# A change to a kernel

A Trainium2 kernel in raw Bass. Each change is traced through the code before it is run; then its result is given, and at the end why.

## The kernel

This version passes the check below. Parts that the changes do not touch are left out, as marked.

~~~python
from contextlib import ExitStack
import numpy as np
import concourse.bass as bass
from concourse import mybir
P = 128
D = 64
NODES = 100000
EDGES = 50000
GE = 512
TU = GE // P
U = 3
AHEAD = 6
NG = -(-EDGES // GE)
EP = NG * GE
# ... lines 15 to 19 left out
TW = 68
# ... lines 21 to 42 left out
    at, out = 0, {}
# ... lines 44 to 52 left out
    def back(self, lag):
        return Step(self.n - lag, self.k + (self.s - lag) // self.u, (self.s - lag) % self.u, self.u)
    def on(self):
        return not isinstance(self.n, int) or 0 <= self.n < NG
# ... lines 57 to 63 left out
def wait(eng, sem, value, passed=None):
    if isinstance(value, int) and value <= 0:
        return
    eng.wait_ge(sem, value)
    if passed is not None and not isinstance(value, int):
        eng.sem_inc(passed, 1)
class Chain:
    def __init__(self, eng, sem, step, per):
        self.eng, self.sem, self.base, self.per, self.i = eng, sem, step.n * per, per, 0
    def link(self, ins):
        self.i += 1
        assert self.i <= self.per
        ins.then_inc(self.sem, 1)
        self.eng.wait_ge(self.sem, self.base + self.i)
    def put(self, ins):
        self.i += 1
        assert self.i <= self.per
        ins.then_inc(self.sem, 1)
    def join(self):
        self.eng.wait_ge(self.sem, self.base + self.i)
    def end(self):
        assert self.i == self.per, (self.i, self.per)
class Norm:
    def __init__(self, sb, sem, name, rows):
        self.rows = rows
        self.sum = sb(f"{name}_sum", [P, rows], F32)
        self.cent = sb(f"{name}_cent", [P, rows, D], F32)
        self.sq = sb(f"{name}_sq", [P, rows, D], F32)
        self.ss = sb(f"{name}_ss", [P, rows], F32)
        self.std = sb(f"{name}_std", [P, rows], F32)
        self.rstd = sb(f"{name}_rstd", [P, rows], F32)
        self.centered = sem(f"{name}_centered")
        self.squared = sem(f"{name}_squared")
        self.summed = sem(f"{name}_summed")
        self.rooted = sem(f"{name}_rooted")
        self.chain = sem(f"{name}_chain")
    def over(self, small):
        return small[:, :].unsqueeze(2).broadcast_to([P, self.rows, D])
    def total(self, v, x):
        return v.tensor_reduce(self.sum[:, :], x, AX, ALU.add)
    def shift(self, v, x):
        v.scalar_tensor_tensor(out=self.cent[:, :, :], in0=self.over(self.sum), scalar=-1.0 / D, in1=x,
                               op0=ALU.mult, op1=ALU.add).then_inc(self.centered, 1)
# ... lines 107 to 109 left out
    def square(self, a, st):
        a.wait_ge(self.centered, st.n + 1)
        wait(a, self.summed, st.n)
        a.activation(self.sq[:, :, :], self.cent[:, :, :], ACT.Square).then_inc(self.squared, 1)
# ... lines 114 to 119 left out
    def sumsq(self, v, st):
        v.wait_ge(self.squared, st.n + 1)
        v.tensor_reduce(self.ss[:, :], self.sq[:, :, :], AX, ALU.add).then_inc(self.summed, 1)
    def root(self, a, st, eps):
        a.wait_ge(self.summed, st.n + 1)
        a.activation(self.std[:, :], self.ss[:, :], ACT.Sqrt, bias=eps, scale=1.0 / D).then_inc(self.rooted, 1)
    def recip(self, v, c, st):
        v.wait_ge(self.rooted, st.n + 1)
        c.link(v.reciprocal(self.rstd[:, :], self.std[:, :]))
    def relu_to(self, v, out):
        return v.scalar_tensor_tensor(out=out, in0=self.cent[:, :, :], scalar=0.0, in1=self.over(self.rstd),
                                      op0=ALU.max, op1=ALU.mult)
class Small:
    def __init__(self, s, name, rows=RN):
        self.rows = rows
        self.sum, self.ss, self.std, self.rstd = [s.sb(f"{name}_{n}", [P, rows]) for n in ("sum", "ss", "std", "rstd")]
        self.sq = s.sb(f"{name}_sq", [P, rows, D])
        self.squared, self.summed, self.rooted, self.inverted = [
            s.sem(f"{name}_{n}") for n in ("squared", "summed", "rooted", "inverted")]
    def over(self, small):
        return small[:, :].unsqueeze(2).broadcast_to([P, self.rows, D])
    def square(self, a, cent, st):
        wait(a, self.summed, st.n)
        a.activation(self.sq[:, :, :], cent, ACT.Square).then_inc(self.squared, 1)
    def sumsq(self, v, st):
        v.wait_ge(self.squared, st.n + 1)
        wait(v, self.rooted, st.n)
        v.tensor_reduce(self.ss[:, :], self.sq[:, :, :], AX, ALU.add).then_inc(self.summed, 1)
    def root(self, a, st, eps):
        a.wait_ge(self.summed, st.n + 1)
        wait(a, self.inverted, st.n)
        a.activation(self.std[:, :], self.ss[:, :], ACT.Sqrt, bias=eps, scale=1.0 / D).then_inc(self.rooted, 1)
    def recip(self, v, st):
        v.wait_ge(self.rooted, st.n + 1)
        v.reciprocal(self.rstd[:, :], self.std[:, :]).then_inc(self.inverted, 1)
class Scope:
# ... lines 156 to 162 left out
    def sb(self, name, shape, dt=F32):
        return self.ctx.enter_context(self.nc.sbuf_tensor(f"{self.tag}_{name}", shape, dt))
    def ps(self, name, shape, dt=F32):
        return self.ctx.enter_context(self.nc.psum_tensor(f"{self.tag}_ps_{name}", shape, dt))
# ... lines 167 to 173 left out
def edge_rows(table, at, width=D):
    return table[bass.ds(at, GE), :].rearrange("(u p) f -> p u f", p=P)
# ... lines 176 to 189 left out
    e.VT = dram("vt", [D, EP])
    e.U1 = dram("u1", [2 * EP, D])
# ... lines 192 to 205 left out
        e.pe_passed, e.sp_passed, e.pool_passed = [keep.sem(f"{n}_passed") for n in ("pe", "sp", "pool")]
        e.cst = keep.sb("consts", [P, CONST_W])
        e.wts = keep.sb("weights", [P, WEIGHT_W])
        e.C = {n: e.cst[:, a:b] for n, (a, b) in CONST_AT.items()}
        e.W = {n: e.wts[:, a:b] for n, (a, b) in WEIGHT_AT.items()}
# ... lines 211 to 224 left out
        e.ptrs = keep.sb("ptrs", [P, CH, 2])
        e.has = keep.sb("has", [P, CH])
# ... lines 227 to 241 left out
def tables(nc, e, dst_row, chunk_id, edge_id, src_idx, dst_idx, node_type, consts, weights):
    UT = 9
    NB = -(-CH // P)
    with ExitStack() as ctx:
# ... lines 246 to 268 left out
        loaded, chain, turned, carried, stored, back = [s.sem(n) for n in
# ... lines 270 to 272 left out
        x_in, copied, typed, row_out = s.sems("x_in", UT), s.sem("copied"), s.sem("typed"), s.sems("row_out", UT)
        types_in, cleared = s.sem("types_in"), s.sem("cleared")
        with nc.Block() as block:
# ... lines 276 to 291 left out
            def _(sp):
# ... lines 293 to 300 left out
                def body(st):
                    if st.on():
                        wait(sp, copied, st.n - (UT - 1), e.sp_passed)
# ... lines 304 to 306 left out
            def _(act):
                act.wait_ge(weights_in, 16)
                act.activation(sig[0:D, :], e.W["skip"][0:D, :], ACT.Sigmoid).then_inc(sig_e, 1)
                def body(st):
                    if st.on():
                        act.wait_ge(copied, st.n + 1)
                        act.wait_ge(typed, st.n + 1)
# ... lines 314 to 318 left out
            def _(v):
# ... lines 320 to 322 left out
                def link(ins):
                    n[0] += 1
                    ins.then_inc(chain, 1)
                    v.wait_ge(chain, n[0])
# ... lines 327 to 333 left out
                v.wait_ge(turned, 1)
# ... lines 335 to 347 left out
                att = e.W["att"].rearrange("p (c m) -> p c m", c=4)
                pri = e.W["pri"].unsqueeze(2).broadcast_to([P, 4, D])
                link(v.tensor_tensor(att, att, pri, ALU.mult))
                link(v.tensor_scalar(e.W["att"], e.W["att"], 1.0 / 8.0, None, ALU.mult))
# ... lines 352 to 377 left out
                        link(v.scalar_tensor_tensor(out=total[:, :], in0=wide[:, :], scalar=e.C["ident"][:, third:third + 1],
                                                    in1=total[:, :], op0=ALU.mult, op1=ALU.add))
# ... lines 380 to 385 left out
                def body(st):
                    if st.on():
# ... lines 388 to 390 left out
                        v.tensor_copy(row[st.s][:, :, D], types[:, bass.ds(st.n * RN, RN)]).then_inc(typed, 1)
# ... lines 392 to 406 left out
            def _(pe):
                wait(pe, loaded, 80, e.pe_passed)
                wait(pe, local_done, 1, e.pe_passed)
                pe.transpose(pt[0:1, :], start[:, CH - 1:CH], e.C["ident"]).then_inc(turned, 1)
                wait(pe, row_done, 1, e.pe_passed)
                pe.matmul(pc[:, :], rows[0:1, 0:P], e.C["ones"][0:1, 0:1], start=True, stop=True).then_inc(carried, 1)
# ... lines 413 to 418 left out
class Dense:
# ... lines 420 to 424 left out
        one = lambda name: s.sb(f"d{name}", [P, RN, D])
# ... lines 426 to 428 left out
        self.hx, self.f1 = one("hx"), one("f1")
        self.h2t, self.h3t = s.sb("dh2t", [P, GE]), s.sb("dh3t", [P, GE])
        self.hid = s.sb("dhid", [P, 2, GE])
# ... lines 432 to 443 left out
    def on(self, b):
        return 0 <= b.n < self.count
# ... lines 446 to 449 left out
    def sync(self, sp, st):
        if self.on(st):
            wait(sp, self.x2_done, st.n - (U - 1), self.e.sp_passed)
            sp.dma_start(self.xin[st.s][:, :, :], node_rows(self.e.x, self.at(st))).then_inc(self.x_in[st.s], 16)
        b = st.back(2)
        if self.on(b):
            wait(sp, self.h2_done, b.n + 1, self.e.sp_passed)
            sp.dma_start(node_rows(self.e.U2, self.at(b) + EP), self.h2[b.s][:, :, :]).then_inc(self.h2_out[b.s], 16)
        b = st.back(4)
        if self.on(b):
            wait(sp, self.h3_done, b.n + 1, self.e.sp_passed)
            wait(sp, self.h3_rows, b.n + 1, self.e.sp_passed)
            sp.dma_start(node_rows(self.e.U3, self.at(b) + EP), self.h3[b.s][:, :, :]).then_inc(self.h3_out[b.s], 16)
        b = st.back(6)
        if self.on(b):
            wait(sp, self.x4_done, b.n + 1, self.e.sp_passed)
            sp.dma_start(node_rows(self.e.out, self.at(b)), self.x4[b.s][:, :, :]).then_inc(self.x4_out[b.s], 16)
    def sync_end(self, sp):
        for sems in (self.h2_out, self.h3_out, self.x4_out):
            for i in range(U):
                wait(sp, sems[i], 16 * len(range(i, self.count, U)), self.e.sp_passed)
    def vector(self, v, st, part):
        e, d, d1, f, f1, g = self.e, st, st.back(1), st.back(2), st.back(3), st.back(4)
        n2, n3, n4 = self.n2, self.n3, self.n4
        if part == 0:
# ... lines 475 to 488 left out
            if self.on(d):
                v.wait_ge(self.x2_done, d.n + 1)
                wait(v, self.c2_done, d.n)
                v.tensor_reduce(n2.sum[:, :], self.x2[d.s][:, :, :], AX, ALU.add).then_inc(self.total2, 1)
            if self.on(g):
                n4.sumsq(v, g)
        if part == 1:
# ... lines 496 to 501 left out
            if self.on(f):
# ... lines 503 to 505 left out
                wait(v, self.hx_done, f.n - (U - 1))
                v.tensor_tensor(self.x3[f.s][:, :, :], self.ps_m[:, :, 0, :], self.x2[f.s][:, :, :], ALU.add).then_inc(self.x3_done, 1)
            if self.on(g):
                wait(v, self.x4_done, g.n)
                v.tensor_tensor(self.hx[:, :, :], self.ps_h[:, :, 1, :], self.x3[g.s][:, :, :], ALU.add).then_inc(self.hx_done, 1)
        if part == 2:
# ... lines 512 to 515 left out
            if self.on(g):
                v.wait_ge(n4.inverted, g.n + 1)
                v.tensor_tensor(self.f1[:, :, :], self.ps_h[:, :, 0, :], n4.over(n4.rstd), ALU.mult).then_inc(self.f1_done, 1)
            if self.on(f):
                n3.sumsq(v, f)
        if part == 3:
            if self.on(g):
# ... lines 523 to 525 left out
                v.wait_ge(self.hx_done, g.n + 1)
                wait(v, self.x4_out[g.s], 16 * g.k)
                v.tensor_tensor(self.x4[g.s][:, :, :], self.f1[:, :, :], self.hx[:, :, :], ALU.add).then_inc(self.x4_done, 1)
    def scalar(self, a, st, part):
        e, d, f, g, d1, f1 = self.e, st, st.back(2), st.back(4), st.back(1), st.back(3)
        eps = e.C["eps"]
        def scale_rows(n, cent, h, b, out, done, rows):
            a.wait_ge(n.inverted, b.n + 1)
            wait(a, out[b.s], 16 * b.k)
            for j in range(rows):
                m = a.activation(h[b.s][:, j, :], cent[:, j, :], ACT.Relu, scale=n.rstd[:, j:j + 1])
            m.then_inc(done, 1)
        if part == 0:
            if self.on(d1):
                scale_rows(self.n2, self.c2[d1.s], self.h2, d1, self.h2_out, self.h2_done, RN)
            if self.on(g):
                a.wait_ge(self.h_ready, g.n + 1)
                self.n4.square(a, self.ps_h[:, :, 0, :], g)
            if self.on(f1):
                scale_rows(self.n3, self.c3[f1.n % 2], self.h3, f1, self.h3_out, self.h3_done, RN - self.ON_V)
        if part == 1:
            if self.on(d1):
                a.wait_ge(self.t2, d1.n + 1)
                a.copy(self.h2t[:, :], self.ps_t2[:, :]).then_inc(self.t2_kept, 1)
            if self.on(g):
                self.n4.root(a, g, eps)
            if self.on(d):
                a.wait_ge(self.c2_done, d.n + 1)
                self.n2.square(a, self.c2[d.s][:, :, :], d)
        if part == 2:
            if self.on(f1):
                a.wait_ge(self.t3, f1.n + 1)
                a.copy(self.h3t[:, :], self.ps_t3[:, :]).then_inc(self.t3_kept, 1)
            if self.on(f):
                a.wait_ge(self.c3_done, f.n + 1)
                self.n3.square(a, self.c3[f.n % 2][:, :, :], f)
            if self.on(d1):
                for half in range(2):
                    a.wait_ge(self.hid_ready, 2 * d1.n + half + 1)
                    a.activation(self.hid[:, half, :], self.ps_hid[half][:, :], ACT.Relu, bias=e.W["b0"]).then_inc(self.hid_kept, 1)
        if part == 3:
            if self.on(d):
                self.n2.root(a, d, eps)
            if self.on(f):
                self.n3.root(a, f, eps)
    def tensor(self, pe, st, part):
        e, m2, d, f = self.e, st.back(2), st.back(1), st.back(3)
        passed = e.pe_passed
        def turn(ps, rows):
            for c in range(4):
                m = pe.transpose(ps[:, c * P:(c + 1) * P], rows[:, 2 * c:2 * c + 2, :].rearrange("p a f -> p (a f)"),
                                 e.C["ident"])
            return m
        if part == 0:
            if self.on(m2):
# ... lines 581 to 583 left out
                for j in range(RN):
                    a, c = j % 2, j // 2
                    if j % 4 == 0:
                        pe.matmul(self.ps_m[:, j:j + 4, :, :], e.ones3[:, :], e.bias_m[:, :, :, :], start=True, stop=False,
                                  skip_group_check=True)
                    m = pe.matmul(self.ps_m[:, j, :, :], self.hid[:, a, c * P:(c + 1) * P], e.w1_pair[:, :, :],
                                  start=False, stop=(j % 4 == 3), skip_group_check=True)
# ... lines 591 to 601 left out
        if part == 2:
            if self.on(d):
                wait(pe, self.t2_kept, d.n + 1, passed)
                for half in range(2):
                    wait(pe, self.hid_kept, 2 * (d.n - 1) + half + 1, passed)
                    pe.matmul(self.ps_hid[half][:, :], e.W["w0"][64 * half:64 * half + 64, :],
                              self.h2t[64 * half:64 * half + 64, :], start=True, stop=True).then_inc(self.hid_ready, 1)
        if part == 3:
            if self.on(f):
                wait(pe, self.t3_kept, f.n + 1, passed)
                wait(pe, self.hx_done, f.n, passed)
                wait(pe, self.f1_done, f.n, passed)
                for bank in range(2):
                    pe.matmul(self.ps_h[:, 4 * bank:4 * bank + 4, :, :], e.ones3[:, :], e.bias_h[:, :, :, :],
                              start=True, stop=False, skip_group_check=True)
                    for c in (2 * bank, 2 * bank + 1):
                        m = pe.matmul(self.ps_h[:, 2 * c:2 * c + 2, :, :], self.h3t[:, c * P:(c + 1) * P],
                                      e.W["wf2"], start=False, stop=(c % 2 == 1), skip_group_check=True)
# ... lines 620 to 622 left out
def dense(nc, e, count):
    with ExitStack() as ctx:
# ... lines 625 to 629 left out
        xd = [s.sb(f"xd{i}", [P, TU, TW]) for i in range(XU)]
# ... lines 631 to 635 left out
        with nc.Block() as block:
            @block.gpsimd
            def _(pool):
                pairs = e.T0.rearrange("n (a b) -> (n a) b", b=2)
                PACE = 6
                for c in range(CH):
                    if c % PACE == 0:
                        wait(pool, den.x2_done, c // PACE, e.pool_passed)
                    if c % PACE == PACE // 2:
                        wait(pool, den.f1_done, c // PACE - 4)
                    pool.indirect_dma_start(pairs, bass.IndirectOffsetOnAxis(ap=e.scat_ptr[:, c:c + 1], axis=0),
                                            e.ptr_pay[:, c, :], None, bounds_check=NP * TW // 2 - 1,
                                            oob_is_err=False).then_inc(ptr_out, 16)
                wait(pool, ptr_out, 16 * CH, e.pool_passed)
                first = -(-CH // PACE)
                for k, b in enumerate(early):
                    i = k % XU
                    wait(pool, xd_out[i], 16 * (k // XU), e.pool_passed)
                    for u in range(TU):
# ... lines 655 to 660 left out
                        pool.indirect_dma_start(xd[i][:, u, :], None, e.T0,
                                                bass.IndirectOffsetOnAxis(ap=e.gather0[:, b, TU + u:TU + u + 1], axis=0),
                                                bounds_check=NP - 1, oob_is_err=False).then_inc(gathered[i], 16)
            @block.sync
            def _(sp):
                for n in range(count + 6):
                    den.sync(sp, den.step(n))
                    for k in stored_at(n):
                        i = k % XU
                        wait(sp, gathered[i], 16 * TU * (k // XU + 1), e.sp_passed)
                        sp.dma_start(edge_rows(e.XD, early[k] * GE, TW), xd[i][:, :, :]).then_inc(xd_out[i], 16)
                den.sync_end(sp)
                for i in range(XU):
                    wait(sp, xd_out[i], 16 * len(range(i, len(early), XU)), e.sp_passed)
            @block.vector
            def _(v):
                for n in range(den.steps()):
                    for part in range(den.PARTS):
                        den.vector(v, den.step(n), part)
            @block.scalar
            def _(a):
                for n in range(den.steps()):
                    for part in range(den.PARTS):
                        den.scalar(a, den.step(n), part)
            @block.tensor
            def _(pe):
                for n in range(den.steps()):
                    for part in range(den.PARTS):
                        den.tensor(pe, den.step(n), part)
def scores(nc, e):
    with ExitStack() as ctx:
        s = Scope(nc, ctx, "sc")
# ... lines 693 to 719 stand in the diff
        with nc.Block() as block:
            @block.gpsimd
            def _(pool):
# ... lines 723 to 729 stand in the diff
                                                bass.IndirectOffsetOnAxis(ap=e.gather0[:, b.n, u:u + 1], axis=0),
                                                bounds_check=NP - 1, oob_is_err=False).then_inc(gathered[i], 16)
                    if b.n in LATE:
                        wait(pool, type_kept, b.n - (U - 1), e.pool_passed)
                        wait(pool, xd_out[i], 16 * (late_of(b.n) - 1), e.pool_passed)
                        for u in range(TU):
                            pool.indirect_dma_start(xg[i][:, TU + u, :], None, e.T0,
                                                    bass.IndirectOffsetOnAxis(ap=e.gather0[:, b.n, TU + u:TU + u + 1], axis=0),
                                                    bounds_check=NP - 1, oob_is_err=False).then_inc(dst_in[i], 16)
                run_groups(pool, body, U, 0)
            @block.sync
            def _(sp):
                def body(st):
                    if st.on():
# ... lines 744 to 750 stand in the diff
                    b = st.back(1)
# ... lines 752 to 764 stand in the diff
                    wait(sp, rows_kept, 2 * b + 2, e.sp_passed)
                    for to, rows in ((e.logit, lrows), (e.dtype_row, trows)):
                        sp.dma_start(to[b * P * P:(b * P + n) * P].rearrange("(r p) -> r p", p=P), rows[0:n, b, :]).then_inc(l_out, 16)
                wait(sp, l_out, 32 * NB, e.sp_passed)
                for sems in (h_out, v_out):
                    for i in range(U):
                        wait(sp, sems[i], 16 * len(range(i, NG, U)), e.sp_passed)
                for i in range(U):
                    wait(sp, xd_out[i], 16 * len([b for b in LATE if b % U == i]), e.sp_passed)
            @block.vector
# ... lines 775 to 781 stand in the diff
                    if st.on():
                        v.wait_ge(gathered[st.s], 16 * TU * (st.k + 1))
                        if st.n in LATE:
                            v.wait_ge(dst_in[st.s], 16 * TU * late_of(st.n))
                        else:
                            v.wait_ge(xd_in[st.s], 16 * early_of(st.n))
                        c.put(nrm.total(v, xg[st.s][:, :, 0:D]))
                    if b.on():
                        v.wait_ge(q_ready, b.n + 1)
                        v.wait_ge(et_in[b.s], 16 * (b.k + 1))
                        wait(v, r_ready, b.n)
# ... lines 793 to 825 stand in the diff
            def _(a):
                def body(st):
                    d, b, g = st.back(1), st.back(2), st.back(4)
                    def keep(side):
                        a.wait_ge(turned, 2 * d.n + side + 1)
                        a.copy(ht[:, 2 * side:2 * side + 2, :], ps_t[:, 2 * side:2 * side + 2, :]).then_inc(ht_kept, 1)
                    if b.on():
# ... lines 833 to 846 stand in the diff
                        for u in range(TU):
# ... lines 848 to 855 stand in the diff
                    n = min(P, CH - b * P)
                    a.copy(lrows[0:n, b, :], ps_t[0:n, b, 0:P]).then_inc(rows_kept, 1)
                    a.copy(trows[0:n, b, :], ps_t[0:n, b, P:2 * P]).then_inc(rows_kept, 1)
            @block.tensor
            def _(pe):
# ... lines 861 to 899 stand in the diff
                for b in range(NB):
                    n = min(P, CH - b * P)
                    pe.transpose(ps_t[0:n, b, 0:P], lmajor[:, b * P:b * P + n], e.C["ident"])
                    m = pe.transpose(ps_t[0:n, b, P:2 * P], tmajor[:, b * P:b * P + n], e.C["ident"])
                m.then_inc(l_turned, 1)
def softmax(nc, e):
    with ExitStack() as ctx:
        s = Scope(nc, ctx, "sm")
        lg, a1, a2, a3, a4, m = [s.sb(n, [P, CH]) for n in ("lg", "a1", "a2", "a3", "a4", "m")]
        ones = s.sb("ones", [P, CH])
        ends = s.sb("ends", [1, 2, P])
        srcs = s.sb("srcs", [P, NG, TU])
        carried = s.sb("carried", [1, P + 1])
        carry = s.sb("carry", [P, 1])
        eid = s.sb("eid", [P, CH], I32)
        eidf = s.sb("eidf", [P, CH])
        ps_a, ps_b, ps_c = s.ps("a", [1, P]), s.ps("b", [1, P]), s.ps("c", [P, 1])
        loaded, stored, chain, p_ready, iot = s.sem("loaded"), s.sem("stored"), s.sem("chain"), s.sem("pr"), s.sem("iot")
        local, turned, row_done, back, alpha_done = [s.sem(n) for n in ("local", "turned", "row", "back", "alpha")]
        max_done = s.sem("maxd")
        with nc.Block() as block:
            @block.sync
            def _(sp):
                sp.dma_start(lg[:, :], e.logit.rearrange("(p j) -> p j", j=CH)).then_inc(loaded, 16)
                wait(sp, alpha_done, 1, e.sp_passed)
                sp.dma_start(e.alpha.rearrange("(p j) -> p j", j=CH), a1[:, :]).then_inc(stored, 16)
                wait(sp, stored, 16, e.sp_passed)
# ... lines 927 to 934 left out
            def _(pe):
                for i in range(4):
# ... lines 937 to 940 left out
                    pe.transpose(ps_a[:, :], val[:, col:col + 1], e.C["ident"])
                    pe.transpose(ps_b[:, :], pre[:, col:col + 1], e.C["ident"]).then_inc(turned, 1)
                    wait(pe, row_done, i + 1, e.pe_passed)
                    row = carried[0:1, 0:P] if i % 2 == 0 else carried[0:1, 1:P + 1]
                    pe.matmul(ps_c[:, :], row, e.C["ones"][0:1, 0:1], start=True, stop=True).then_inc(back, 1)
            @block.vector
            def _(v):
                n = [0]
                def link(ins):
                    n[0] += 1
                    ins.then_inc(chain, 1)
                    v.wait_ge(chain, n[0])
                def seg_scan(i, val, pre, x, is_max):
                    rev = slice(None, None, -1 if i % 2 else 1)
# ... lines 955 to 961 left out
                    v.wait_ge(turned, i + 1)
# ... lines 963 to 994 left out
                link(v.reciprocal(a1[:, :], a1[:, :]))
# ... lines 996 to 998 left out
                last, frst = e.ptrs[:, :, 0], e.ptrs[:, :, 1]
# ... lines 1000 to 1006 left out
                choose(e.idx1, last, eidf[:, :], EP)
                choose(e.idxsd, frst, eidf[:, :], 0)
                link(v.tensor_copy(srcs[:, :, :], e.gather0[:, :, 0:TU]))
                choose(e.idx2, last, srcs[:, :, :].rearrange("p a b -> p (a b)"), EP)
def attend(nc, e):
    with ExitStack() as ctx:
# ... lines 1013 to 1016 left out
        xd = slots("xd", [P, TU, TW])
# ... lines 1018 to 1021 left out
        hx = slots("hx", [P, TU, 2 * D])
        xh = slots("xh", [P, GE])
        ps_m = [s.ps(f"m{i}", [P, GE]) for i in range(U)]
        ps_y = [s.ps(f"y{i}", [P, TU, D]) for i in range(2)]
        ps_t = s.ps("t", [P, GE])
        nrm = s.norm("n", TU)
        v_in, et_in, al_in, same_in, dty_in, xd_in, h_out, xh_out = [
            s.sems(n) for n in ("v", "et", "al", "sa", "dt", "xd", "ho", "xho")]
        vx_done, m_ready, am_done, agg_done, aggx_done, y_ready, x1_kept, h_done, turned, kept = [
            s.sem(n) for n in ("vx", "mr", "am", "ag", "agx", "yr", "x1", "h", "tu", "kept")]
        with nc.Block() as block:
            @block.sync
            def _(sp):
                def body(st):
                    i, at = st.s, st.n * GE
                    if st.on():
                        wait(sp, vx_done, st.n - (U - 1), e.sp_passed)
                        for half in range(2):
                            sp.dma_start(vin[i][half * D:(half + 1) * D, :], e.VT[:, bass.ds(at, GE)]).then_inc(v_in[i], 16)
                        sp.dma_start(et[i][:, :], over_parts(e.etype_row, at, P)).then_inc(et_in[i], 16)
                    b = st.back(1)
                    if b.on():
                        wait(sp, aggx_done, b.n - (U - 1), e.sp_passed)
# ... lines 1045 to 1047 left out
                        wait(sp, y_ready, b.n - (U - 1), e.sp_passed)
                        sp.dma_start(xd[b.s][:, :, :], edge_rows(e.XD, b.n * GE, TW)).then_inc(xd_in[b.s], 16)
                run_groups(sp, body, U, 1)
            @block.vector
            def _(v):
                def body(st):
# ... lines 1054 to 1061 left out
                    if g.on():
                        v.wait_ge(y_ready, g.n + 1)
                        nrm.total(v, ps_y[g.n % 2][:, :, :]).then_inc(nrm.chain, 1)
# ... lines 1065 to 1069 left out
                    if g.on():
                        v.wait_ge(nrm.chain, 2 * g.n + 1)
                        v.wait_ge(x1_kept, g.n + 1)
                        wait(v, h_done, g.n)
# ... lines 1074 to 1089 left out
                    if g.on():
                        v.wait_ge(nrm.rooted, g.n + 1)
                        v.reciprocal(nrm.rstd[:, :], nrm.std[:, :]).then_inc(nrm.chain, 1)
# ... lines 1093 to 1103 left out
            def _(a):
                def body(st):
                    g, t = st.back(4), st.back(5)
                    if g.on():
                        i = g.s
                        a.wait_ge(y_ready, g.n + 1)
                        a.wait_ge(nrm.chain, 2 * g.n + 1)
                        wait(a, turned, g.n - (U - 1))
                        wait(a, h_out[i], 16 * g.k)
                        a.copy(hx[i][:, :, D:2 * D], ps_y[g.n % 2][:, :, :]).then_inc(x1_kept, 1)
                    if t.on():
                        a.wait_ge(turned, t.n + 1)
                        wait(a, xh_out[t.s], 16 * t.k)
                        a.copy(xh[t.s][:, :], ps_t[:, :]).then_inc(kept, 1)
                    if g.on():
                        nrm.sum_squares(a, g)
                    if t.on():
                        a.wait_ge(kept, t.n + 1)
                        a.dma_start(e.XH1[:, bass.ds(t.n * GE, GE)], xh[t.s][:, :]).then_inc(xh_out[t.s], 16)
                    if g.on():
                        nrm.root(a, g, e.C["eps"])
                        a.wait_ge(nrm.chain, 2 * g.n + 2)
                        for u in range(TU):
                            m = a.activation(hx[i][:, u, 0:D], nrm.cent[:, u, :], ACT.Relu, scale=nrm.rstd[:, u:u + 1])
                        m.then_inc(h_done, 1)
                        a.wait_ge(h_done, g.n + 1)
                        a.dma_start(edge_rows(e.U1, g.n * GE), hx[i][:, :, 0:D]).then_inc(h_out[i], 16)
                run_groups(a, body, U, 5)
                for sems in (h_out, xh_out):
# ... lines 1133 to 1135 left out
            def _(pe):
                def body(st):
                    d, f, t = st.back(1), st.back(3), st.back(5)
                    if t.on():
                        wait(pe, h_done, t.n + 1, e.pe_passed)
# ... lines 1141 to 1143 left out
                        m.then_inc(turned, 1)
                    if f.on():
                        ps = ps_y[f.n % 2]
                        wait(pe, aggx_done, f.n + 1, e.pe_passed)
                        wait(pe, xd_in[f.s], 16 * (f.k + 1), e.pe_passed)
                        wait(pe, nrm.centered, f.n - 1, e.pe_passed)
# ... lines 1150 to 1170 left out
def difference(nc, e):
    with ExitStack() as ctx:
# ... lines 1173 to 1177 left out
        prod = [s.sb(f"prod{i}", [D, GE]) for i in range(U)]
# ... lines 1179 to 1184 left out
        scale = s.sb("scale", [P, 1])
        ps_t = [s.ps(f"t{i}", [D, GE]) for i in range(U)]
        ps_p, ps_l, ps_b = s.ps("p", [P, TU, D]), s.ps("l", [D, GE]), s.ps("b", [P, TU, D])
# ... lines 1188 to 1190 left out
        turned, last_done, hb_done, prod_done, diff_done, sd_done = [
            s.sem(n) for n in ("tu", "ld", "hb", "pd", "dd", "sdd")]
        p_ready, c_kept, b_ready, b_kept, sq1, sq2 = [s.sem(n) for n in ("pr", "ck", "br", "bk", "sq1", "sq2")]
        cleared, fin, tot_done, n_ready, gate_done, rooted, clip_done = [
            s.sem(n) for n in ("clr", "fin", "td", "nr", "gd", "rt", "cl")]
        pos = lambda st: st.n * -1 + (NG - 1)
        with nc.Block() as block:
            @block.gpsimd
            def _(pool):
                def body(st):
                    wait(pool, turned, st.n - (AHEAD - 1), e.pool_passed)
                    wait(pool, sq1, st.n - (AHEAD - 1), e.pool_passed)
# ... lines 1203 to 1205 left out
            def _(sp):
                def body(st):
                    if st.on():
                        i, at = st.s, pos(st) * GE
                        wait(sp, sd_done, st.n - (U - 1), e.sp_passed)
                        sp.dma_start(hd[i][:, :], e.XH1[0:D, bass.ds(at, GE)]).then_inc(hd_in[i], 16)
                        sp.dma_start(same[i][:, :], over_parts(e.same_next, at, D)).then_inc(same_in[i], 16)
                    b = st.back(4)
                    if b.on():
                        wait(sp, b_kept, b.n + 1, e.sp_passed)
                        sp.dma_start(edge_rows(e.SD, pos(b) * GE), sdr[b.s][:, :, :]).then_inc(sd_out[b.s], 16)
                run_groups(sp, body, U, 4)
                for i in range(U):
                    wait(sp, sd_out[i], 16 * len(range(i, NG, U)), e.sp_passed)
            @block.vector
            def _(v):
                v.memset(nacc[D:P, :, :], 0.0).then_inc(cleared, 1)
                def body(st):
                    b = st.back(1)
                    if b.on():
                        v.wait_ge(turned, b.n + 1)
                        v.wait_ge(hb_done, b.n + 1)
                        wait(v, p_ready, b.n - (U - 1))
                        v.tensor_tensor(prod[b.s][:, :], ps_t[b.s][:, :], hb[b.s][:, :], ALU.mult).then_inc(prod_done, 1)
# ... lines 1230 to 1236 left out
                    if b.on():
                        v.wait_ge(prod_done, b.n + 1)
                        v.tensor_tensor(ps_t[b.s][:, :], ps_t[b.s][:, :], hb[b.s][:, :], ALU.subtract).then_inc(diff_done, 1)
# ... lines 1240 to 1254 left out
                def link(ins):
                    n[0] += 1
                    ins.then_inc(fin, 1)
                    v.wait_ge(fin, n[0])
# ... lines 1259 to 1261 left out
                v.wait_ge(rooted, 1)
# ... lines 1263 to 1271 left out
            def _(a):
                def body(st):
                    b = st.back(2)
                    if st.on():
# ... lines 1276 to 1278 left out
                        a.activation(junk_s[:, :, :], hs[r.s][:, :, :], ACT.Square,
                                     accum_out=nacc[:, 0, bass.ds(st.n, 1)]).then_inc(sq1, 1)
                    if b.on():
                        a.wait_ge(b_ready, b.n + 1)
                        wait(a, sd_out[b.s], 16 * b.k)
                        a.copy(sdr[b.s][:, :, :], ps_b[:, :, :]).then_inc(b_kept, 1)
# ... lines 1285 to 1329 left out
def propagate(nc, e):
    with ExitStack() as ctx:
# ... lines 1332 to 1340 left out
        ps_t, ps_x = [s.ps(f"t{i}", [D, GE]) for i in range(U)], [s.ps(f"x{i}", [P, TU, D]) for i in range(U)]
        ps_f = s.ps("f", [D, GE])
        nrm = s.norm("n", TU)
        gathered = s.sems("g", AHEAD)
        same_in, x1_in, x2_out, h2_out = [s.sems(n) for n in ("sa", "x1", "x2", "h2")]
        gm_done, turned, agg_done, f_ready, relu_done, x2_done, x_ready, h_done = [
# ... lines 1347 to 1452 left out
def mlp(nc, e):
    with ExitStack() as ctx:
# ... lines 1455 to 1461 left out
        hid = s.sb("hid", [P, GE])
        x3 = [s.sb(f"x3{i}", [D, GE]) for i in range(U)]
        hx = [s.sb(f"hx{i}", [P, TU, 2 * D]) for i in range(U)]
        xh = [s.sb(f"xh{i}", [P, GE]) for i in range(U)]
        ps_t = [s.ps(f"t{i}", [D, GE]) for i in range(U)]
# ... lines 1467 to 1469 left out
        nrm = s.norm("n", TU)
        gathered = s.sems("g", AHEAD)
        own_in, same_in, x2_in, h_out, xh_out = [s.sems(n) for n in ("own", "sa", "x2", "ho", "xo")]
        t_ready, o_ready, agg_done, hh_done, h1_ready, hid_done, h2_ready, x3_done = [
            s.sem(n) for n in ("tr", "or", "ag", "hh", "h1", "hid", "h2", "x3")]
        x_ready, x_kept, h_done, hx_turned, kept, last_done = [s.sem(n) for n in ("xr", "xk", "hd", "ht", "kp", "ld")]
# ... lines 1476 to 1603 left out
def heads(nc, e):
    with ExitStack() as ctx:
# ... lines 1606 to 1610 left out
        ht = s.sb("ht", [D, GE])
        qt = [s.sb(f"qt{i}", [D, GE]) for i in range(U)]
        vt = [s.sb(f"vt{i}", [D, GE]) for i in range(U)]
        prod = s.sb("prod", [D, GE])
# ... lines 1615 to 1624 left out
        ps_t, ps_q, ps_k, ps_v, ps_s = s.ps("t", [D, GE]), s.ps("q", [D, GE]), s.ps("k", [D, GE]), s.ps("v", [D, GE]), s.ps("s", [P, GE])
        ps_h = [s.ps(f"h{i}", [P, TU, 2 * D]) for i in range(U)]
        nrm = s.norm("n", TU)
# ... lines 1628 to 1819 left out
        at = WEIGHT_AT[name][0] + col
# ... lines 1821 to 1825 left out
    for half in range(2):
# ... lines 1827 to 1839 left out
    for half in range(2):
        put("w0", i["L2_gnn_W0"], half * D)
        for copy in range(2):
# ... lines 1843 to 1853 left out
    for half in range(2):
# ... lines 1855 to 1892 left out
~~~

## The check

Each version is built for the chip and then run in the instruction-level simulator with its race detector on. The run must end, and the outputs must be finite and agree with the reference within bounds. A version can fail by a data race, a semaphore race, a deadlock, NaN or inf, wrong values, a read of memory that it has not written, or a refusal by the build. The simulator fills memory that was never written with NaN and refuses most reads of bytes that still belong to an earlier tile. The race detector takes semaphore waits and drains, with what follows from them, as order. Queue order serves between TensorE's matmuls and transposes, except in the row-tile case below; on another engine it does not order a compute instruction's write after an earlier compute instruction's read, whatever the distance. It also counts as data races, when nothing orders them, two engines on one PSUM bank and 32-partition quadrant, reads included; two matmuls from different row tiles of one tiling mode into one bank and quadrant; and two Pool instructions in which different Q7 cores both read or both write the same 16 partitions, the cores being counted from each operand's start partition. A wait on an engine's compute instruction covers its earlier compute instructions. Most reads of SBUF or PSUM bytes last written under another tensor's name are refused, padding included.

## Change 1, to the kernel above

~~~diff
--- before.py
+++ after.py
@@ -693,27 +693,30 @@
         R = 2 * TU
         NB = -(-CH // P)
         xg = [s.sb(f"xg{i}", [P, R, TW]) for i in range(U)]
-        hid = [s.sb(f"h{i}", [P, R, D]) for i in range(U)]
-        onehot = s.sb("onehot", [P, R, 4])
+        hid = [s.sb(f"h{i}", [P, TU, D]) for i in range(U)]
+        cent = [s.sb(f"cent{i}", [P, R, D]) for i in range(2)]
+        rstd = [s.sb(f"rstd{i}", [P, R]) for i in range(2)]
+        onehot, typed = s.sb("onehot", [P, R, 4]), s.sb("typed", [P, R, 4])
         hx = [s.sb(f"hx{i}", [P, R, 4, D]) for i in range(U)]
         ht = s.sb("ht", [P, 4, GE])
         et = [s.sb(f"et{i}", [P, GE], I32) for i in range(U)]
         qx = s.sb("qx", [P, 4, GE])
-        kv = [s.sb(f"kv{i}", [P, GE]) for i in range(U)]
-        prod = s.sb("prod", [D, GE])
-        lsum = s.sb("lsum", [P, TU, D])
+        kv = [s.sb(f"v{i}", [D, GE]) for i in range(U)]
+        kk = [s.sb(f"kk{i}", [P, GE]) for i in range(U)]
+        prod = s.sb("prod", [P, GE])
+        lsum = s.sb("lsum", [P, TU, P])
         lmajor, tmajor = s.sb("lmajor", [P, CH]), s.sb("tmajor", [P, CH])
         lrows, trows = s.sb("lrows", [P, NB, P]), s.sb("trows", [P, NB, P])
         type_kept = s.sem("tk")
         ps_t = s.ps("t", [P, 4, GE])
-        ps_q, ps_kv, ps_r, ps_l = s.ps("q", [P, GE]), s.ps("kv", [P, GE]), s.ps("r", [D, GE]), s.ps("l", [P, TU, D])
+        ps_q, ps_kv, ps_r, ps_l = s.ps("q", [P, GE]), s.ps("kv", [P, GE]), s.ps("r", [P, GE]), s.ps("l", [P, TU, P])
         nrm = s.norm("n", R)
         gathered, et_in, h_out, xd_in, v_out = [s.sems(n) for n in ("g", "et", "ho", "xd", "vo")]
         dst_in, xd_out = s.sems("di"), s.sems("xdo")
         early_of = lambda n: len([b for b in range(n % U, n + 1, U) if b not in LATE])
         late_of = lambda n: len([b for b in range(n % U, n + 1, U) if b in LATE])
         l_turned, rows_kept, l_out = s.sem("lt"), s.sem("rk"), s.sem("lo")
-        h_done, hx_done, turned, ht_kept, q_ready, kv_ready = [
+        u_done, hx_done, turned, ht_kept, q_ready, kv_ready = [
             s.sem(n) for n in ("h", "hx", "tu", "hk", "q", "kv")]
         q_used, r_ready, kv_kept, prod_done, l_ready, l_kept = [s.sem(n) for n in ("qu", "rr", "kvk", "pd", "lr", "lk")]
         ptr_c = s.sem("ptr")
@@ -723,7 +726,6 @@
                 def body(st):
                     b = st
                     i = b.s
-                    wait(pool, h_done, b.n - (U - 1), e.pool_passed)
                     wait(pool, ptr_c, b.n - (U - 1), e.pool_passed)
                     for u in range(TU):
                         pool.indirect_dma_start(xg[i][:, u, :], None, e.T0,
@@ -744,7 +746,7 @@
                         wait(sp, q_used, st.n - (U - 1), e.sp_passed)
                         sp.dma_start(et[st.s][:, :], over_parts(e.etype_row, st.n * GE, P)).then_inc(et_in[st.s], 16)
                         if st.n not in LATE:
-                            wait(sp, h_done, st.n - (U - 1), e.sp_passed)
+                            wait(sp, ptr_c, st.n - (U - 1), e.sp_passed)
                             wait(sp, type_kept, st.n - (U - 1), e.sp_passed)
                             wait(sp, xd_out[st.s], 16 * late_of(st.n), e.sp_passed)
                             sp.dma_start(xg[st.s][:, TU:R, :], edge_rows(e.XD, st.n * GE, TW)).then_inc(xd_in[st.s], 16)
@@ -752,13 +754,14 @@
                     if b.on() and b.n in LATE:
                         wait(sp, dst_in[b.s], 16 * TU * late_of(b.n), e.sp_passed)
                         sp.dma_start(edge_rows(e.XD, b.n * GE, TW), xg[b.s][:, TU:R, :]).then_inc(xd_out[b.s], 16)
-                    if b.on():
-                        wait(sp, h_done, b.n + 1, e.sp_passed)
-                        sp.dma_start(edge_rows(e.U1, b.n * GE + EP), hid[b.s][:, 0:TU, :]).then_inc(h_out[b.s], 16)
+                    b = st.back(2)
+                    if b.on():
+                        wait(sp, u_done, b.n + 1, e.sp_passed)
+                        sp.dma_start(edge_rows(e.U1, b.n * GE + EP), hid[b.s][:, :, :]).then_inc(h_out[b.s], 16)
                     b = st.back(3)
                     if b.on():
                         wait(sp, kv_kept, b.n + 1, e.sp_passed)
-                        sp.dma_start(e.VT[:, bass.ds(b.n * GE, GE)], kv[b.s][D:P, :]).then_inc(v_out[b.s], 16)
+                        sp.dma_start(e.VT[:, bass.ds(b.n * GE, GE)], kv[b.s][:, :]).then_inc(v_out[b.s], 16)
                 run_groups(sp, body, U, 3)
                 for b in range(NB):
                     n = min(P, CH - b * P)
@@ -775,7 +778,7 @@
             def _(v):
                 def body(st):
                     b, g = st.back(2), st.back(3)
-                    c = Chain(v, nrm.chain, st, 3)
+                    c = Chain(v, nrm.chain, st, 4)
                     def mask(r):
                         return v.scalar_tensor_tensor(out=qx[:, r, :], in0=et[b.s][:, :], scalar=e.C["rels"][:, r:r + 1],
                                                       in1=ps_q[:, :], op0=ALU.is_equal, op1=ALU.mult)
@@ -793,33 +796,37 @@
                         mask(0)
                     if st.on():
                         c.join()
-                        nrm.shift(v, xg[st.s][:, :, 0:D])
+                        wait(v, u_done, st.n - 1)
+                        wait(v, hx_done, 2 * (st.n - 1))
+                        v.scalar_tensor_tensor(out=cent[st.n % 2][:, :, :], in0=nrm.over(nrm.sum), scalar=-1.0 / D,
+                                               in1=xg[st.s][:, :, 0:D], op0=ALU.mult, op1=ALU.add).then_inc(nrm.centered, 1)
                     if b.on():
                         mask(1)
                         mask(2)
                         mask(3).then_inc(q_used, 1)
+                    if st.on():
+                        nrm.sumsq(v, st)
                     if g.on():
                         v.wait_ge(r_ready, g.n + 1)
                         v.wait_ge(kv_kept, g.n + 1)
                         wait(v, l_ready, g.n)
-                        v.tensor_tensor(prod[:, :], ps_r[:, :], kv[g.s][0:D, :], ALU.mult).then_inc(prod_done, 1)
-                    if st.on():
-                        nrm.sumsq(v, st)
-                        v.tensor_copy(e.ptrs[:, bass.ds(st.n * TU, TU), :], xg[st.s][:, 0:TU, TW - 2:TW]).then_inc(ptr_c, 1)
-                        wait(v, hx_done, st.n)
+                        v.tensor_tensor(prod[:, :], ps_r[:, :], kk[g.s][:, :], ALU.mult).then_inc(prod_done, 1)
+                    if st.on():
+                        wait(v, hx_done, 2 * st.n)
                         c.put(v.tensor_tensor(onehot[:, :, :], e.C["types"].unsqueeze(1).broadcast_to([P, R, 4]),
                                               xg[st.s][:, :, D:D + 1].broadcast_to([P, R, 4]), ALU.is_equal))
-                        nrm.recip(v, c, st)
-                        wait(v, h_out[st.s], 16 * st.k)
-                        nrm.relu_to(v, hid[st.s][:, :, :]).then_inc(h_done, 1)
-                        v.wait_ge(h_done, st.n + 1)
+                        v.tensor_copy(e.ptrs[:, bass.ds(st.n * TU, TU), :], xg[st.s][:, 0:TU, TW - 2:TW]).then_inc(ptr_c, 1)
+                        v.wait_ge(nrm.rooted, st.n + 1)
+                        inv = rstd[st.n % 2]
+                        c.link(v.reciprocal(inv[:, :], nrm.std[:, :]))
+                        c.link(v.tensor_tensor(typed[:, :, :], onehot[:, :, :], inv[:, :].unsqueeze(2).broadcast_to([P, R, 4]), ALU.mult))
                         wait(v, turned, 2 * (st.n - (U - 1)))
                         for r in range(2):
-                            m = v.tensor_tensor(hx[st.s][:, r * TU:(r + 1) * TU, :, :],
-                                                hid[st.s][:, r * TU:(r + 1) * TU, :].unsqueeze(2).broadcast_to([P, TU, 4, D]),
-                                                onehot[:, r * TU:(r + 1) * TU, :].unsqueeze(3).broadcast_to([P, TU, 4, D]),
-                                                ALU.mult)
-                        m.then_inc(hx_done, 1)
+                            half = slice(r * TU, (r + 1) * TU)
+                            v.scalar_tensor_tensor(out=hx[st.s][:, half, :, :],
+                                                   in0=cent[st.n % 2][:, half, :].unsqueeze(2).broadcast_to([P, TU, 4, D]), scalar=0.0,
+                                                   in1=typed[:, half, :].unsqueeze(3).broadcast_to([P, TU, 4, D]),
+                                                   op0=ALU.max, op1=ALU.mult).then_inc(hx_done, 1)
                         c.end()
                 run_groups(v, body, U, 3)
             @block.scalar
@@ -833,14 +840,26 @@
                         a.wait_ge(kv_ready, b.n + 1)
                         wait(a, prod_done, b.n - (U - 1))
                         wait(a, v_out[b.s], 16 * b.k)
-                        a.copy(kv[b.s][:, :], ps_kv[:, :]).then_inc(kv_kept, 1)
+                        a.copy(kk[b.s][0:D, :], ps_kv[0:D, :])
+                        a.copy(kk[b.s][D:P, :], ps_kv[0:D, :])
+                        a.copy(kv[b.s][:, :], ps_kv[D:P, :]).then_inc(kv_kept, 1)
                     if d.on():
                         keep(0)
                     if st.on():
-                        nrm.square(a, st)
+                        a.wait_ge(nrm.centered, st.n + 1)
+                        wait(a, nrm.summed, st.n)
+                        a.activation(nrm.sq[:, :, :], cent[st.n % 2][:, :, :], ACT.Square).then_inc(nrm.squared, 1)
                         a.copy(tmajor[:, bass.ds(st.n * TU, TU)], xg[st.s][:, TU:R, D]).then_inc(type_kept, 1)
                     if d.on():
                         keep(1)
+                    if st.on():
+                        nrm.root(a, st, e.C["eps"])
+                    if d.on():
+                        a.wait_ge(nrm.chain, 4 * d.n + 3)
+                        wait(a, h_out[d.s], 16 * d.k)
+                        for u in range(TU):
+                            m = a.activation(hid[d.s][:, u, :], cent[d.n % 2][:, u, :], ACT.Relu, scale=rstd[d.n % 2][:, u:u + 1])
+                        m.then_inc(u_done, 1)
                     if g.on():
                         a.wait_ge(l_ready, g.n + 1)
                         wait(a, l_kept, g.n)
@@ -848,8 +867,6 @@
                             c = g.n * TU + u
                             m = a.activation(lsum[:, u, :], ps_l[:, u, :], ACT.Copy, accum_out=lmajor[:, c:c + 1])
                         m.then_inc(l_kept, 1)
-                    if st.on():
-                        nrm.root(a, st, e.C["eps"])
                 run_groups(a, body, U, 4)
                 a.wait_ge(l_turned, 1)
                 for b in range(NB):
@@ -861,39 +878,39 @@
                 def body(st):
                     d, b, g = st.back(1), st.back(2), st.back(4)
                     if d.on():
-                        wait(pe, hx_done, d.n + 1, e.pe_passed)
                         wait(pe, ht_kept, 2 * d.n, e.pe_passed)
                         for side in range(2):
+                            wait(pe, hx_done, 2 * d.n + side + 1, e.pe_passed)
                             for u in range(TU):
                                 for c in range(2):
                                     m = pe.transpose(ps_t[:, 2 * side + c, u * P:(u + 1) * P],
-                                                     hx[d.s][:, (1 - side) * TU + u, 2 * c:2 * c + 2, :].rearrange("p a f -> p (a f)"),
+                                                     hx[d.s][:, side * TU + u, 2 * c:2 * c + 2, :].rearrange("p a f -> p (a f)"),
                                                      e.C["ident"])
                             m.then_inc(turned, 1)
+                        wait(pe, ht_kept, 2 * d.n + 1, e.pe_passed)
+                        wait(pe, kv_kept, d.n, e.pe_passed)
+                        for c in range(2):
+                            m = pe.matmul(ps_kv[:, :], e.W["kv"][:, c * P:(c + 1) * P], ht[:, c, :], start=(c == 0), stop=(c == 1))
+                        m.then_inc(kv_ready, 1)
+                        wait(pe, ht_kept, 2 * d.n + 2, e.pe_passed)
+                        wait(pe, q_used, d.n, e.pe_passed)
+                        for c in range(2):
+                            m = pe.matmul(ps_q[:, :], e.W["q"][:, c * P:(c + 1) * P], ht[:, 2 + c, :], start=(c == 0), stop=(c == 1))
+                        m.then_inc(q_ready, 1)
+                    if b.on():
+                        wait(pe, q_used, b.n + 1, e.pe_passed)
+                        wait(pe, prod_done, b.n, e.pe_passed)
+                        for r in (0, 2, 1, 3):
+                            half = ps_r[(r // 2) * D:(r // 2) * D + D, :]
+                            m = pe.matmul(half, e.W["att"][:, r * D:(r + 1) * D], qx[:, r, :], start=(r % 2 == 0), stop=(r % 2 == 1),
+                                          skip_group_check=True)
+                        m.then_inc(r_ready, 1)
                     if g.on():
                         wait(pe, prod_done, g.n + 1, e.pe_passed)
                         wait(pe, l_kept, g.n, e.pe_passed)
                         for u in range(TU):
-                            m = pe.transpose(ps_l[:, u, :], prod[:, u * P:(u + 1) * P], e.C["ident"][0:D, 0:D])
+                            m = pe.transpose(ps_l[:, u, :], prod[:, u * P:(u + 1) * P], e.C["ident"])
                         m.then_inc(l_ready, 1)
-                    if d.on():
-                        wait(pe, ht_kept, 2 * d.n + 1, e.pe_passed)
-                        wait(pe, q_used, d.n, e.pe_passed)
-                        for c in range(2):
-                            m = pe.matmul(ps_q[:, :], e.W["q"][:, c * P:(c + 1) * P], ht[:, c, :], start=(c == 0), stop=(c == 1))
-                        m.then_inc(q_ready, 1)
-                    if b.on():
-                        wait(pe, q_used, b.n + 1, e.pe_passed)
-                        wait(pe, prod_done, b.n, e.pe_passed)
-                        for r in range(4):
-                            m = pe.matmul(ps_r[:, :], e.W["att"][:, r * D:(r + 1) * D], qx[:, r, :], start=(r == 0), stop=(r == 3))
-                        m.then_inc(r_ready, 1)
-                    if d.on():
-                        wait(pe, ht_kept, 2 * d.n + 2, e.pe_passed)
-                        wait(pe, kv_kept, d.n, e.pe_passed)
-                        for c in range(2):
-                            m = pe.matmul(ps_kv[:, :], e.W["kv"][:, c * P:(c + 1) * P], ht[:, 2 + c, :], start=(c == 0), stop=(c == 1))
-                        m.then_inc(kv_ready, 1)
                 run_groups(pe, body, U, 4)
                 wait(pe, l_kept, NG)
                 wait(pe, type_kept, NG)
~~~

### Trace

**Step 1. Inventory, in diff order.**
- Buffers: `hid` shrinks to `[P, TU, D]`; `cent` and `rstd` get 2 slots each; `typed`, `kk` x3 are new; `kv` becomes `[D, GE]`; `prod`, `lsum` are widened.
- PSUM: `ps_r` to `[P, GE]`, `ps_l` to `[P, TU, P]`. Semaphore `h_done` becomes `u_done`.
- Pool: the `h_done` wait goes, `ptr_c` stays.
- SP: the XD load waits on `ptr_c`; the U1 store moves to lag 2 on `u_done`; the VT store takes all of `kv`.
- Vector: chain of 4; shift writes `cent`; `sumsq` comes before `prod`; `prod` reads `kk`; `typed` is added; two `hx` ops each increment `hx_done`.
- Scalar: three copies from `ps_kv`; square from `cent`; `root` earlier; a new relu loop into `hid`.
- Tensor: `hx_done` waits per side; side 0 is now the source; order is transposes, kv, q, r, l. `r` is written in two 64-partition halves.

**Step 2. Space.** `ps_t` takes 4 banks, and `ps_q`, `ps_kv`, `ps_r`, `ps_l` one each (`ps_l` is 4*128*4 = 2048 bytes). That is 8 banks, which fits. SBUF grows by 4096 + 64 + 128 + 6144 + 1024 - 3072 = 8384 bytes per partition. The full total cannot be formed, since the constant and weight widths are left out.

**Step 3. The chain.** `Chain(v, nrm.chain, st, 4)` has base 4n. The members are `total` (put, 4n+1), `onehot` (put, 4n+2), `reciprocal` (link, 4n+3) and `typed` (link, 4n+4). `c.end()` sees 4. Scalar's `a.wait_ge(nrm.chain, 4 * d.n + 3)` therefore means that the reciprocal is finished, and the increments come from one engine in order. The count agrees.

**Step 4. `cent` and `rstd` reuse.** Does shift at n=2 overwrite `cent[0]` while group 0 is still read? It waits `u_done >= 1` (relu of group 0) and `hx_done >= 2` (both halves of group 0). The square of group 0 precedes that relu on scalar. `rstd[0]` is rewritten later in the same vector body, after the same `u_done` wait. Both reuses are ordered.

**Step 5. `nrm.sum`, `nrm.std`, `onehot`, `typed`.** `total` at n writes `sum` after `sumsq` of n-1 waited `squared >= n`, which follows `centered`, so the earlier shift is covered. `root` at n writes `std` after `summed >= n+1`, which vector increments after the reciprocal of n-1. `onehot` waits `hx_done >= 2n`, which covers the reads of `onehot` by `typed` and of `typed` by the hx ops of n-1. All ordered.

**Step 6. `xg` release.** Pool's reload of the source half waits `ptr_c >= n-2`. The copy incrementing it comes after total, shift and onehot on vector, and a wait covers earlier instructions. Scalar reads only column D of the destination half, and `type_kept` guards that half in both loaders. The relu reads `cent`, not `xg`. Closed.

**Step 7. Operands.** `a.copy(kk[b.s][D:P, :], ps_kv[0:D, :])` moves 64 partitions from start 0 to start 64, and the `kv` copy moves them from 64 to 0. Each has one fp32 PSUM input. `prod` has one PSUM and one SBUF input. The r matmuls write partitions 0-63 for r=0,2 with `start` at 0 (`r % 2 == 0`), stop never there; they pair (0, 2) both with `start=True`, since 0 and 2 are both even. Is the order right? `half` uses `r // 2`: r=0,1 go to half 0 and r=2,3 to half 1. So the previous sentence is wrong: half 0 gets r=0 (start) then r=1 (stop), and half 1 gets r=2 (start) then r=3 (stop). The Trainium skill's PSUM page states that a first matmul clears written bits only over the quadrants it writes, so the two halves do not disturb each other.

**Step 8. The new tensor order.** Previously `l` came before `r`; now `r` comes first. The waits:
- tensor, r, b = n-2: `wait(pe, prod_done, b.n, e.pe_passed)`
- tensor, l, g = n-4: `wait(pe, prod_done, g.n + 1, e.pe_passed)`, then `m.then_inc(l_ready, 1)`
- vector, prod, g = n-3: `v.wait_ge(r_ready, g.n + 1)`, `v.wait_ge(kv_kept, g.n + 1)`, `wait(v, l_ready, g.n)`

Body 2: r(0) waits `prod_done >= 0`, skipped. `r_ready` = 1.
Body 3: r(1) waits `prod_done >= 1`. Vector body 3 issues prod(0), needing `r_ready >= 1`, `kv_kept >= 1` and `l_ready >= 0`. All are met, so `prod_done` = 1 and r(1) runs, `r_ready` = 2. There is no l yet, as g = -1.
Body 4: r(2) waits `prod_done >= 2`, which needs prod(1). Vector body 4 has g = 1: `r_ready >= 2` is met, `kv_kept >= 2` is met by scalar body 3, and `l_ready >= 1` needs l(0). l(0) is in tensor body 4, in the `if g.on():` block after r(2).

Does anything else increment `l_ready` or `prod_done`? Each has one `then_inc`, in those two blocks. Tensor stands at the r(2) wait with `prod_done` = 1, vector stands at `l_ready >= 1` with 0. The cycle closes for every timing. In the old order l(0) came first, needing only `prod_done >= 1`, and freed vector.

**Step 9. Is body 4 reached?** Vector body 3's shift needs `u_done >= 2`, given by scalar body 2 (d=1), after keep(0) and keep(1) of group 1, whose transposes are in tensor body 2. The same holds one body later: tensor body 4's q(3) needs `q_used >= 3`, from vector's masks of group 2 in body 4, which precede prod(1) there. Scalar's keep(1) for group 3 needs transposes of group 3, and its square of group 4 needs shift(4), both before the blocked points. So tensor really arrives at r(2). The definition of `run_groups` is left out; the lags in the printed bodies fix the order within a body, and the l(0) block cannot overtake r(2) on one queue.

**Step 10. Other places.** `ht[:, 0:2]` is rewritten by keep(0) after `kv_ready` of the previous group was waited on; `ht[:, 2:4]` is rewritten after `turned` 2d+2, which tensor increments after the previous q. `kk` reuse waits `prod_done >= b-2`. `ps_l` reuse waits `l_kept`. No unordered pair turns up before body 4.

**Step 11. Weighing.** The buffers, chain and PSUM halves hold up. The certain fault is the reordering of r ahead of l: r(2) waits for prod(1), prod(1) waits for l(0), and l(0) is queued behind r(2). No schedule avoids it, and no race was found ahead of it. The forecast is a deadlock in the fifth body of `scores`.

Verdict before the run: it deadlocks (chance of passing: 3 in 100).

### Result

The version was refused by the build.

~~~text
AssertionError: scalar_tensor_tensor: in0 lowers to [[512, 128], [64, 4], [0, 4], [1, 64]], which has 3 free dimensions of more than one element; the compiler back end takes at most two besides the partition dimension (contiguous dimensions merge: slice or rearrange the operand so that they do, or issue one scalar_tensor_tensor per outer index) (the compiler back end: "ScalarTensorTensor instruction requires 2D or 3D inputs")
  line 777, in scores: @block.vector
  line 831, in _: run_groups(v, body, U, 3)
  line 63, in run_groups: body(Step(n, n // u, n % u, u))
  line 826, in body: v.scalar_tensor_tensor(out=hx[st.s][:, half, :, :],
~~~

## Trying a fix

The build refuses the `hx` operation at line 826. Its `in0` is half of `cent` viewed as `[P, TU, 4, D]`, which lowers to steps 64, 0 and 1 with counts 4, 4 and 64. The repeat step of 0 sits between the others, so nothing merges and three free dimensions remain, where two are allowed. The change set this off by replacing `tensor_tensor` with `scalar_tensor_tensor`. A repair has to issue one operation per row `u`, with `hx_done` raised only by the fourth of each half, since tensor and vector count two per group. The other new `scalar_tensor_tensor`, into `cent`, needs only two. Behind the refusal stands the deadlock of step 8: r(2) waits for prod(1), which waits for l(0), queued behind r(2). The `ps_l` block must precede the `ps_r` block.

~~~diff
--- before.py
+++ after.py
@@ -823,9 +823,10 @@
                         wait(v, turned, 2 * (st.n - (U - 1)))
                         for r in range(2):
-                            half = slice(r * TU, (r + 1) * TU)
-                            v.scalar_tensor_tensor(out=hx[st.s][:, half, :, :],
-                                                   in0=cent[st.n % 2][:, half, :].unsqueeze(2).broadcast_to([P, TU, 4, D]), scalar=0.0,
-                                                   in1=typed[:, half, :].unsqueeze(3).broadcast_to([P, TU, 4, D]),
-                                                   op0=ALU.max, op1=ALU.mult).then_inc(hx_done, 1)
+                            for u in range(r * TU, (r + 1) * TU):
+                                m = v.scalar_tensor_tensor(out=hx[st.s][:, u, :, :],
+                                                           in0=cent[st.n % 2][:, u, :].unsqueeze(1).broadcast_to([P, 4, D]), scalar=0.0,
+                                                           in1=typed[:, u, :].unsqueeze(2).broadcast_to([P, 4, D]),
+                                                           op0=ALU.max, op1=ALU.mult)
+                            m.then_inc(hx_done, 1)
                         c.end()
                 run_groups(v, body, U, 3)
@@ -898,4 +899,10 @@
                             m = pe.matmul(ps_q[:, :], e.W["q"][:, c * P:(c + 1) * P], ht[:, 2 + c, :], start=(c == 0), stop=(c == 1))
                         m.then_inc(q_ready, 1)
+                    if g.on():
+                        wait(pe, prod_done, g.n + 1, e.pe_passed)
+                        wait(pe, l_kept, g.n, e.pe_passed)
+                        for u in range(TU):
+                            m = pe.transpose(ps_l[:, u, :], prod[:, u * P:(u + 1) * P], e.C["ident"])
+                        m.then_inc(l_ready, 1)
                     if b.on():
                         wait(pe, q_used, b.n + 1, e.pe_passed)
@@ -906,10 +913,4 @@
                                           skip_group_check=True)
                         m.then_inc(r_ready, 1)
-                    if g.on():
-                        wait(pe, prod_done, g.n + 1, e.pe_passed)
-                        wait(pe, l_kept, g.n, e.pe_passed)
-                        for u in range(TU):
-                            m = pe.transpose(ps_l[:, u, :], prod[:, u * P:(u + 1) * P], e.C["ident"])
-                        m.then_inc(l_ready, 1)
                 run_groups(pe, body, U, 4)
                 wait(pe, l_kept, NG)
~~~

Per row, `in0` has counts 4 and 64, `in1` likewise, and `out` is contiguous, so the build should accept them. The last operation of a half covers the earlier three, and `hx_done` still rises twice per group. With `ps_l` first, l(n-4) needs only prod(n-4) from the vector body before, which frees prod(n-3) and then r(n-2). The remaining risks are the SBUF total and a build rule on the shifted 64-partition copies; both look smaller than the faults mended. Chance of passing: 82 in 100.

The patched version passed the check.

The run confirms that the build accepts both edits together and that the check passes, though not on a chip. The swap was not tested alone. The patch cures the fault for the check, giving up one operation per half and r ahead of l. "A repair has to issue one operation per row" is false: one per type also fits. "must precede" is false: a second `prod` slot could serve. "needs only prod(n-4)": it also waits on `l_kept`.

## Why change 1 failed

The deciding rule is the build's own, named in the message: a `scalar_tensor_tensor` takes at most two free dimensions of more than one element, counted after contiguous ones merge. Before the change, the `hx` operation was a `tensor_tensor` with the same kind of broadcast of `hid`; being another instruction protected it. For the order of tensor's blocks, a block that frees another engine may not be queued behind a wait which that engine can satisfy only after the block has run.

On a chip. The build refuses this version, so no program exists and nothing reaches a chip.

The trace in hindsight. Step 7, "Operands", checked partitions, PSUM inputs and start flags, but never the new `scalar_tensor_tensor` with `in0=...unsqueeze(2).broadcast_to([P, TU, 4, D])`. Steps 4 and 5 speak of the hx ops only for counts and order. It was assumed that an access pattern legal for the old `tensor_tensor` is legal for the instruction replacing it. The printed shapes give the dimensions, but the limit itself is named only by the message.

The deadlock of step 8 recounts correctly from the printed waits. It was never run, since the build stopped first, so step 11 was wrong to forecast it as the outcome. The patched version does not have it: the `ps_l` transposes now stand ahead of r, and l(0) needs `prod_done` 1, which vector body 3 supplies. Its `l_kept` wait is for 0 and is skipped.

To carry over. When an operation is written as a `scalar_tensor_tensor`, write out each operand's merged [step, count] list: at most two free dimensions of more than one element may remain. A step-0 dimension between two real ones, as here, leaves three. Do this before following semaphores, because a build refusal comes ahead of any deadlock.
